# A change to a kernel

A Trainium2 kernel in raw Bass. Each change is traced through the code before it is run; then its result is given, and at the end why.

## The inputs

From the reference program:

~~~python
kernel_name = 'mk_decoder_preln_d1_seqx_r4_8e77e9'
~~~

The reference program's inputs, by name, type and shape:

~~~text
x: float32 [32, 128, 512]
ctx_1024: float32 [32, 128, 256]
fside_BxSx2_0: float32 [32, 128, 2]
L0_attn_Wq: float32 [512, 512]
L0_attn_Wk: float32 [512, 512]
L0_attn_Wv: float32 [512, 512]
L0_attn_Wo: float32 [512, 512]
L0_xattn_Wq: float32 [512, 512]
L0_xattn_Wkv: float32 [256, 1024]
L0_xattn_Wout: float32 [512, 512]
L0_xattn_bout: float32 [512]
L0_ffn_wq_gate: int32 [1408, 512]
L0_ffn_s_gate: float32 [1408]
L0_ffn_wq_up: int32 [1408, 512]
L0_ffn_s_up: float32 [1408]
L0_ffn_wq_down: int32 [512, 1408]
L0_ffn_s_down: float32 [512]
~~~

## The kernel

This version passes the check below. Parts that the changes do not touch are left out, as marked.

~~~python
import math
from contextlib import ExitStack, contextmanager
import numpy as np
import concourse.bass as bass
from concourse import mybir
P = 128
B = 32
D = 512
KT = D // P
CD = 256
CKT = CD // P
H1, DK1 = 16, 32
H2, DK2 = 32, 16
HID = 1408
HT = HID // P
G = 4
NS = H1 // G
NC = H2 // G
# ... lines 19 to 24 left out
HALF = 4
# ... lines 26 to 63 left out
PIECES = [(kind, j, min(2, HT - j)) for j in range(0, HT, 2) for kind in "gud"]
# ... lines 65 to 69 left out
def piece_source(n, wg, wu, wd):
    kind, j, m = PIECES[n]
# ... lines 72 to 74 left out
def piece_view(n, flat):
    kind, j, m = PIECES[n]
# ... lines 77 to 95 left out
def attention_phase(nc, fp32, fp32r, ALU, ACT, AX, x, ctx_in, pos, consts,
                    wq1, wk1, wv1, wo1, wq2, wkv2, wo2, bout, x2_dram, shared_f, shared, ident, mhalf_c, ffn):
    es = ExitStack()
    with es:
        def sb(name, shape, dt=fp32):
            return es.enter_context(nc.sbuf_tensor(name, shape, dt))
        def sem(name):
            return es.enter_context(nc.semaphore(name))
        WSRC = [("q1", wq1, KT, D), ("k1", wk1, KT, D), ("v1", wv1, KT, D), ("o1", wo1, KT, D),
                ("kv2", wkv2, CKT, 2 * D), ("q2", wq2, KT, D), ("o2", wo2, KT, D)]
        WHI = {n: shared[:, 2 * i, :].rearrange("p (k m) -> p k m", k=KT) for i, (n, _, _, _) in enumerate(WSRC[:3])}
        WLO = {n: shared[:, 2 * i + 1, :].rearrange("p (k m) -> p k m", k=KT) for i, (n, _, _, _) in enumerate(WSRC[:3])}
        LOADED = {n: shared_f[:, 2 * i + 1, :].rearrange("p (k m) -> p k m", k=KT) for i, (n, _, _, _) in enumerate(WSRC[:3])}
# ... lines 109 to 113 left out
        bout_b = sb("bout_b", [P, D])
        cos2 = sb("cos2", [P, B, DK2])
        sin2 = sb("sin2", [P, B, DK2])
        one_c = sb("one_c", [P, 1])
        xA, xB = sb("xA", [P, D]), sb("xB", [P, D])
        x1A, x1B, x2 = sb("x1A", [P, D]), sb("x1B", [P, D]), sb("x2", [P, D])
        z1, z2 = sb("z1", [P, D]), sb("z2", [P, D])
        z1T_h, z1T_l = sb("z1T_h", [P, KT, P], fp32r), sb("z1T_l", [P, KT, P], fp32r)
        z2T_h, z2T_l = sb("z2T_h", [P, KT, P], fp32r), sb("z2T_l", [P, KT, P], fp32r)
        cx = sb("cx", [P, CD])
        cxT_h, cxT_l = sb("cxT_h", [P, CKT, P], fp32r), sb("cxT_l", [P, CKT, P], fp32r)
        rope_buf = sb("rope_buf", [P, 8, D])
        RA = {n: rope_buf[:, j, :] for j, n in enumerate(("q1", "k1", "q2", "k2"))}
        RB = {n: rope_buf[:, 4 + j, :] for j, n in enumerate(("q1", "k1", "q2", "k2"))}
        qT1, kT1 = sb("qT1", [P, KT, P]), sb("kT1", [P, KT, P])
        qT2, kT2e, kT2o = sb("qT2", [P, KT, P]), sb("kT2e", [P, KT, P]), sb("kT2o", [P, KT, P])
        v1 = sb("v1", [P, D])
        v2e, v2o = sb("v2e", [P, H2 // 2, 2, DK2]), sb("v2o", [P, H2 // 2, 2, DK2])
        NP = 3
# ... lines 133 to 143 stand in the diff
        r0 = {n: sb(f"r0{n}", [P, 1]) for n in (1, 2)}
        nt = {n: sb(f"nt{n}", [P, 4]) for n in (1, 2)}
        fst, fmv = sb("fst", [P, TPB, 6]), sb("fmv", [P, TPB, 2])
        window = sb("range_window", [P, 3, WINDOW], mybir.dt.int32)
        rng, rng_col = sb("range_per_window", [P, TURNS]), sb("range_per_partition", [P, 1])
# ... lines 149 to 155 stand in the diff
        PA, PB, PC = bank[0], bank[1], bank[6]
        SC = [bank[2], bank[3]]
        TA, TB, TC = bank[4], bank[5], bank[7]
        TP = [TA, TB]
        FZ = [SC[0], SC[1], PA, PC]
# ... lines 161 to 166 left out
        mv_r = {n: sem(f"mean_var{n}_ready") for n in (1, 2)}
        ve_r = {n: sem(f"var_eps{n}_ready") for n in (1, 2)}
        rs_r = {n: sem(f"rough_rstd{n}_ready") for n in (1, 2)}
        z_r = {n: sem(f"z{n}_ready") for n in (1, 2)}
        zT_d = {n: sem(f"z{n}T_done") for n in (1, 2)}
        zT_hi = {n: sem(f"z{n}T_hi_ready") for n in (1, 2)}
        zT_lo = {n: sem(f"z{n}T_lo_ready") for n in (1, 2)}
        cxT_d, cxT_hi, cxT_lo = sem("ctxT_done"), sem("ctxT_hi_ready"), sem("ctxT_lo_ready")
        NAMES = ("q1", "k1", "q2", "k2")
        pj = {n: sem(f"proj_{n}_done") for n in NAMES + ("v1", "v2", "o1", "o2")}
        ab = {n: sem(f"rope_{n}_products") for n in NAMES}
        rot = {n: sem(f"rope_{n}_ready") for n in NAMES}
        rT_d = {n: sem(f"{n}_transposed") for n in NAMES}
        rT_r = {n: sem(f"{n}T_ready") for n in NAMES}
        v1_r, v2_r = sem("v1_ready"), sem("v2_ready")
# ... lines 182 to 192 stand in the diff
        dstep = sem("vector_small_step")
        aggr, masked = sem("vector_aggregates"), sem("scores_masked")
        f_xn, f_w = sem("ffn_x2_loaded"), [sem(f"ffn_piece{n}_loaded") for n in range(HEAD)]
        f_hi, f_lo = sem("ffn_piece_hi_ready"), sem("ffn_piece_lo_ready")
        f_mv, f_ve, f_rs, f_z = sem("ffn_mean_var_ready"), sem("ffn_var_eps_ready"), sem("ffn_rough_rstd_ready"), sem("ffn_z_ready")
# ... lines 198 to 201 left out
        def wait(eng, s, value):
            if not isinstance(value, int) or value > 0:
                eng.wait_ge(s, value)
        def chunks(sq, cq):
            return ([(1, c) for c in range(NS)] if sq is not None else []) + \
                   ([(2, c) for c in range(NC)] if cq is not None else [])
        def is_first(q):
            return isinstance(q, int) and q == 0
        def head(kind, c, j):
            return (P // DK1) * j + c if kind == 1 else (P // DK2) * j + c
        def first_chunk(cq, oq):
            if cq is None:
                return 0 if oq is None else (NS + NC) * B
            return NS + (NS + NC) * cq
        def first_pair(cq, oq):
            if cq is None:
                return 0 if oq is None else (NS + NC) // 2 * B
            return NS // 2 + (NS + NC) // 2 * cq
        def slots(cq):
            return 0 if cq is None else NS
        LT, LA = 2, 3
        STEPS = NS + NC + LA
# ... lines 224 to 228 left out
        DVE_ROPE_K2 = 13
# ... lines 230 to 250 left out
        def _(sp):
            sp.dma_start(xA[:, :], x[0, :, :]).then_inc(x_in, 16)
            sp.dma_start(pos_sb[:, :], pos).then_inc(pos_in, 16)
            for n, (name, src, k, m) in enumerate(WSRC):
                if n == 2:
                    sp.dma_start(cst[:, :], consts).then_inc(c_in, 16)
                    sp.dma_start(bout_b[:, :], bout.partition_broadcast(P)).then_inc(c_in, 16)
                sp.dma_start(whole(name), src.rearrange("(k p) n -> p k n", p=P)).then_inc(w_in[name], 16)
            def turn(sq, cq, nx, nz, oq):
# ... lines 260 to 263 left out
                if sq is not None:
                    wait(sp, cxT_d, sq)
                    sp.dma_start(cx[:, :], ctx_in[sq, :, :]).then_inc(cx_in, 16)
                    wait(sp, x1_r, sq)
                    sp.dma_start(xB[:, :], x[sq, :, :]).then_inc(xb_in, 16)
                if nz is not None:
                    sp.wait_ge(z_r[1], nz)
                    sp.dma_start(xA[:, :], x[nz, :, :]).then_inc(x_in, 16)
                if oq is not None:
                    sp.wait_ge(x2_r, oq + 1)
                    sp.dma_start(x2_dram[oq, :, :], x2[:, :]).then_inc(x2_out, 16)
            def load_ffn_head():
                sp.wait_ge(rng_p, 1)
                sp.dma_start(rng_line[:, :], rng_col[:, :]).then_inc(rng_row, 16)
                sp.wait_ge(pj["v1"], B)
                sp.wait_ge(x2_out, 16 * (B - 3))
# ... lines 280 to 284 left out
        def _(pool):
# ... lines 286 to 290 left out
            pool.memset(one_c[:, :], 1.0).then_inc(c_zero, 1)
# ... lines 292 to 295 left out
                               base=0, pattern=[[-1, P]], channel_multiplier=1).then_inc(c_ready, 1)
            def rough_rstd(n, q):
                pool.wait_ge(ve_r[n], q + 1)
                pool.tensor_tensor(r0[n][:, :], ve[n][:, :], mhalf_c[:, 0:1], ALU.pow).then_inc(rs_r[n], 1)
# ... lines 300 to 339 stand in the diff
                for name in names:
                    pool.wait_ge(w_hi, len(EARLY) + LATE.index(name) + 1)
                    pool.tensor_tensor(WLO[name][:, :, :], whole(name), WHI[name][:, :, :], ALU.subtract)\
                        .then_inc(w_lo["pool"], 1)
            rough_rstd(1, 0)
# ... lines 345 to 347 left out
        def _(pe):
            def transpose4(dst, src, k=KT):
                for j in range(k):
                    last = nc.tensor.transpose(dst[:, j * P:(j + 1) * P], src(j), ident[:, :])
                return last
            def project(dst, th, tl, name, k, cols=slice(0, D), lo_ready=None, fresh=False):
                hi, lo = WHI[name], WLO[name]
                if fresh:
                    if name in EARLY:
                        pe.wait_ge(w_lo["dve"], EARLY.index(name) + 1)
                    else:
                        pe.wait_ge(w_lo["pool"], LATE.index(name) + 1)
                n = 0
                for a, w in ((th, hi), (th, lo), (tl, hi)):
                    if a is tl and lo_ready is not None:
                        pe.wait_ge(*lo_ready)
                    for j in range(k):
                        last = nc.tensor.matmul(dst[:, :], a[:, j, :], w[:, j, cols],
                                                start=(n == 0), stop=(n == 3 * k - 1))
                        n += 1
                return last
            def scores(kind, c, slot, m):
                for j in range(G):
                    if kind == 1:
                        r, q, k = DK1 * c, qT1, kT1
                    else:
                        r, q, k = 2 * DK2 * (c // 2), qT2, (kT2e, kT2o)[c % 2]
# ... lines 375 to 377 left out
            def attend(kind, c, slot):
                for j in range(G):
                    if kind == 1:
                        r, dst, v = DK1 * c, PC, v1[:, head(1, c, j) * DK1:(head(1, c, j) + 1) * DK1]
                        start, stop = True, True
                    else:
                        pair = head(2, c, j) // 2
                        r, dst, v = 2 * DK2 * (c // 2), PB, (v2e, v2o)[c % 2][:, pair, :, :].rearrange("p a d -> p (a d)")
# ... lines 386 to 388 left out
                last.then_inc(av_d, 1)
            def columns(t):
                return lambda j: t[:, j * P:(j + 1) * P]
            def turn(sq, cq, nx, nz, oq):
                order = chunks(sq, cq)
                n0, s0, par = first_chunk(cq, oq), slots(cq), first_pair(cq, oq)
                has_s, has_c, has_n, has_o = sq is not None, cq is not None, nx is not None, oq is not None
                if has_n:
# ... lines 397 to 404 stand in the diff
                    project_q2(cq)
                for t in range(STEPS):
                    if t < len(order):
                        kind, c = order[t]
                        wait(pe, p_r, n0 + t - 1)
                        if kind == 1 and c == 0:
                            pe.wait_ge(rT_r["q1"], sq + 1)
# ... lines 412 to 430 stand in the diff
                            pe.wait_ge(ab["q2"], cq + 1)
                        else:
                            wait(pe, v1_r, nx)
                        project(PA, z1T_h, z1T_l, "q1", KT, lo_ready=(zT_lo[1], nx + 1), fresh=is_first(nx)).then_inc(pj["q1"], 1)
                    if t == 4 and has_n:
                        if has_o:
                            pe.wait_ge(x2_r, oq + 1)
                        else:
                            wait(pe, ab["k1"], nx)
                        project(PB, z1T_h, z1T_l, "k1", KT, fresh=is_first(nx)).then_inc(pj["k1"], 1)
                    if t == PE_CTX and has_s:
                        pe.wait_ge(cx_in, 16 * (sq + 1))
                        if has_c:
                            pe.wait_ge(rT_r["k2"], cq + 1)
                        transpose4(TC, columns(cx), CKT).then_inc(cxT_d, 1)
# ... lines 446 to 462 stand in the diff
                        pe.wait_ge(rT_r["q1"], nx + 1)
                        transpose4(TC, columns(RA["k1"])).then_inc(rT_d["k1"], 1)
                    if t == PE_K2 and has_s:
                        if has_n:
                            pe.wait_ge(v1_r, nx + 1)
                        elif has_c:
                            pe.wait_ge(ab["q2"], cq + 1)
                        project(PA, cxT_h, cxT_l, "kv2", CKT, slice(0, D), fresh=is_first(sq)).then_inc(pj["k2"], 1)
                    if t == PE_V2 and has_s:
                        pe.wait_ge(x1_r, sq + 1)
                        project(PC, cxT_h, cxT_l, "kv2", CKT, slice(D, 2 * D)).then_inc(pj["v2"], 1)
                    if t == PE_Z2 and has_s:
                        pe.wait_ge(z_r[2], sq + 1)
                        if has_n:
                            pe.wait_ge(rT_r["k1"], nx + 1)
# ... lines 478 to 484 stand in the diff
                            pe.wait_ge(zT_lo[1], nx + 1)
                        elif has_c:
                            pe.wait_ge(rT_r["q2"], cq + 1)
                        transpose4(TP[u % 2], lambda j, s=(s0 + u) % NP: prob[:, s, j, :]).then_inc(pT_d, 1)
                    if 0 <= t - LA < len(order):
                        u = t - LA
                        kind, c = order[u]
                        pe.wait_ge((pTe_r, pTo_r)[u % 2], par + u // 2 + 1)
                        if kind == 1 and c == 0:
                            pe.wait_ge(v1_r, sq + 1)
                            wait(pe, v2_r, sq)
                        if kind == 2 and c == 0:
                            pe.wait_ge(v2_r, cq + 1)
                            if has_n:
                                pe.wait_ge(ab["k1"], nx + 1)
                            elif has_o:
                                pe.wait_ge(x2_r, oq + 1)
                        attend(kind, c, (s0 + u) % NP)
            def transpose_ffn_head():
                pe.wait_ge(f_z, 1)
                for k in range(KT):
# ... lines 506 to 525 stand in the diff
                transpose4(TC, columns(RA["k2"])).then_inc(rT_d["k2"], 1)
            pe.wait_ge(c_ready, 2)
            schedule(turn, pe.Fori)
        @block.scalar
        def _(act):
# ... lines 531 to 533 left out
            def split_high(names):
                for name in names:
                    act.wait_ge(w_in[name], 16)
                    nc.scalar.activation(WHI[name][:, :, :], whole(name), ACT.Copy).then_inc(w_hi, 1)
            split_high(EARLY)
# ... lines 539 to 553 stand in the diff
                        nc.scalar.activation(ffn["zT_h"][:, k, :], FZ[k][:, :], ACT.Copy).then_inc(f_zTh, 1)
                if has_n:
                    act.wait_ge(zT_d[1], nx + 1)
                    wait(act, pj["v1"], nx)
                    nc.scalar.activation(flat(z1T_h), TA[:, :], ACT.Copy).then_inc(zT_hi[1], 1)
# ... lines 559 to 565 stand in the diff
                        nc.scalar.activation(flat(qT2), TB[:, :], ACT.Copy).then_inc(rT_r["q2"], 1)
# ... lines 567 to 583 stand in the diff
                        act.wait_ge(pT_d, n0 + u + 1)
                        wait(act, av_d, n0 + u - NP + 1)
                        nc.scalar.activation(probT[:, (s0 + u) % NP, :, :].rearrange("p g t -> p (g t)"),
                                             TP[1][:, :], ACT.Copy).then_inc(pTo_r, 1)
                    if t == READ_CTX and has_s:
# ... lines 589 to 596 stand in the diff
                    if t == READ_V1 and has_n:
                        act.wait_ge(pj["v1"], nx + 1)
                        if has_s:
                            act.wait_ge(av_d, n0 + NS)
                        nc.scalar.activation(v1[:, :], PA[:, :], ACT.Copy).then_inc(v1_r, 1)
                    if t == PE_Z2 and has_s:
                        act.wait_ge(zT_d[2], sq + 1)
                        nc.scalar.activation(flat(z2T_h), TC[:, :], ACT.Copy).then_inc(zT_hi[2], 1)
                if has_s:
                    act.wait_ge(pj["v2"], sq + 1)
                    act.wait_ge(av_d, n0 + len(order))
                    v2p = PC[:, :].rearrange("p (g a d) -> p g a d", a=2, d=DK2)
                    nc.scalar.activation(v2e[:, :, 0, :], v2p[:, :, 0, :], ACT.Copy)
                    nc.scalar.activation(v2o[:, :, 1, :], v2p[:, :, 1, :], ACT.Copy).then_inc(v2_r, 1)
            def split_ffn_head():
                for n in range(HEAD):
                    act.wait_ge(f_w[n], 16)
                    nc.scalar.activation(ffn["hi"][n], ffn["raw"][n], ACT.Copy, bias=-ZERO_POINT).then_inc(f_hi, 1)
            schedule(turn, act.Fori, after_last=split_ffn_head)
        @block.vector
        def _(dve):
# ... lines 618 to 622 left out
            pos_t = pos_sb[:, :].rearrange("p (b c) -> p b c", c=2)
            full_s = ang_s[:, :].rearrange("p (b c i) -> p b c i", b=B, c=2)
# ... lines 625 to 637 left out
            nc.vector.tensor_scalar(ang_c[:, :], ang_c[:, :], -1.0, math.pi / 2, ALU.mult, ALU.add).then_inc(tab, 1)
# ... lines 639 to 647 left out
            def flat(t):
                return t[:, :, :].rearrange("p k t -> p (k t)")
            def statistics(n, tile, q):
# ... lines 651 to 654 left out
                nc.vector.tensor_scalar(ve[n][:, :], mv[n][:, 1:2], EPS, None, ALU.add).then_inc(ve_r[n], 1)
            def normalise(n, tile, z, q):
# ... lines 657 to 662 left out
                wait(dve, zT_d[n], q)
                nc.vector.tensor_scalar(z[:, :], tile[:, :], mv[n][:, 0:1], t[:, 3:4], ALU.subtract, ALU.mult)\
                    .then_inc(z_r[n], 1)
            def rope(n, q, src, w, cos, sin, scale):
                h = D // w
                dve.wait_ge(pj[n], q + 1)
                wait(dve, rT_d[n], q)
                nc.vector.scalar_tensor_tensor(
                    out=RA[n][:, :].rearrange("p (h j) -> p h j", j=w), in0=src[:, :].rearrange("p (h j) -> p h j", j=w),
                    scalar=scale, in1=cos.to_broadcast([P, h, w]), op0=ALU.mult, op1=ALU.mult)
                for e in range(2):
                    last = nc.vector.scalar_tensor_tensor(
                        out=RB[n][:, :].rearrange("p (h j e) -> p h j e", j=w // 2, e=2)[:, :, :, e],
                        in0=src[:, :].rearrange("p (h j e) -> p h j e", j=w // 2, e=2)[:, :, :, 1 - e], scalar=scale,
                        in1=sin.rearrange("p o (j e) -> p o j e", e=2)[:, :, :, e].to_broadcast([P, h, w // 2]),
                        op0=ALU.mult, op1=ALU.mult)
                last.then_inc(ab[n], 1)
            def ffn_statistics():
# ... lines 681 to 688 left out
                nc.vector.tensor_scalar(fve[:, :], fmv[:, :, 1], EPS, None, ALU.add).then_inc(f_ve, 1)
            def ffn_normalise():
                dve.wait_ge(f_rs, 1)
                link(nc.vector.tensor_tensor(fnt[:, 0, :], fve[:, :], fr0[:, :], ALU.mult))
                link(nc.vector.tensor_tensor(fnt[:, 1, :], fnt[:, 0, :], fr0[:, :], ALU.mult))
                link(nc.vector.tensor_scalar(fnt[:, 2, :], fnt[:, 1, :], -0.5, 1.5, ALU.mult, ALU.add))
                link(nc.vector.tensor_tensor(fnt[:, 3, :], fnt[:, 2, :], fr0[:, :], ALU.mult))
                for s in range(TPB):
                    last = nc.vector.tensor_scalar(ffn["xn"][:, s, :], ffn["xn"][:, s, :], fmv[:, s, 0:1], fnt[:, 3, s:s + 1],
                                                   ALU.subtract, ALU.mult)
# ... lines 699 to 711 stand in the diff
                order = chunks(sq, cq)
                n0, s0 = first_chunk(cq, oq), slots(cq)
                has_s, has_c, has_n, has_o = sq is not None, cq is not None, nx is not None, oq is not None
                m0 = NS * sq if has_s else None
                in_loop = has_c and not isinstance(cq, int)
                if in_loop:
                    small["base"], small["n"] = small["n"] - 2 * LOOP_STEPS + LOOP_STEPS * cq, 0
                if has_n:
# ... lines 720 to 726 stand in the diff
                        nc.vector.tensor_tensor(ffn["zT_l"][:, k, :], FZ[k][:, :], ffn["zT_h"][:, k, :], ALU.subtract).then_inc(f_zTl, 1)
                if has_c and not has_s:
                    rope("q2", cq, PA, DK2, cos2[:, bass.ds(cq, 1), :], sin2[:, bass.ds(cq, 1), :], DK2 ** -0.5)
                    ffn_statistics()
                for t in range(STEPS):
                    if t == (3 if has_s else 0) and has_c:
                        dve.wait_ge(rT_d["k2"], cq + 1)
                        nc.vector.tensor_scalar(flat(kT2e), TC[:, :], even, None, ALU.mult)
                        nc.vector.tensor_scalar(flat(kT2o), TC[:, :], odd, None, ALU.mult).then_inc(rT_r["k2"], 1)
                    if t < len(order):
                        s = (s0 + t) % NP
                        dve.wait_ge(s_done, n0 + t + 1)
                        wait(dve, p_r, n0 + t - NP + 1)
                        scored = SC[t % 2][:, :].rearrange("p (g k) -> p g k", g=G)
                        if order[t][0] == 1:
                            wait(dve, pT_d, n0 + t - NP + 1)
                            nc.vector.tensor_tensor(prob[:, s, :, :], scored, causal[:, :].unsqueeze(1).to_broadcast([P, G, P]),
                                                    ALU.add).then_inc(masked, 1)
                            dve.wait_ge(masked, m0 + t + 1)
# ... lines 746 to 751 stand in the diff
                        wait(dve, av_d, n0 + u - NP + 1)
# ... lines 753 to 759 stand in the diff
                        dve.wait_ge(pj["o2"], oq + 1)
                        dve.wait_ge(x1b_r, oq + 1)
                        wait(dve, x2_out, 16 * oq)
                        nc.vector.tensor_tensor(x2[:, :], PB[:, :], x1B[:, :], ALU.add).then_inc(x2_r, 1)
                    if t == DVE_RANGE and in_loop:
                        dve.wait_ge(rng_in, 48 * (cq - 1))
                        nc.vector.tensor_reduce(out=rng[:, bass.ds(cq - 2, 1)], in_=window[:, :, :].rearrange("p a n -> p (a n)"),
                                                op=ALU.max, axis=AX, apply_absolute_value=True).then_inc(rng_r, 1)
                    if t == DVE_FFN_NORM and has_c and not has_s:
# ... lines 769 to 778 stand in the diff
                        dve.wait_ge(cxT_hi, sq + 1)
                        low(cxT_l, TC[:, 0:CD], cxT_h, cxT_lo)
                    if t == 5 and nz is not None:
# ... lines 782 to 790 stand in the diff
                        dve.wait_ge(pj["o1"], sq + 1)
                        dve.wait_ge(xb_in, 16 * (sq + 1))
                        wait(dve, x1b_r, sq)
                        nc.vector.tensor_tensor(x1A[:, :], PC[:, :], xB[:, :], ALU.add).then_inc(x1_r, 1)
                        dve.wait_ge(x1_r, sq + 1)
                        statistics(2, x1A, sq)
                    if t == DVE_NORM2 and has_s:
                        normalise(2, x1A, z2, sq)
                    if t == DVE_ROPE_K2 and has_s:
                        rope("k2", sq, PA, DK2, cos2[:, bass.ds(sq, 1), :], sin2[:, bass.ds(sq, 1), :], 1.0)
                    if t == 11 and has_n:
                        dve.wait_ge(rT_d["k1"], nx + 1)
                        nc.vector.tensor_copy(flat(kT1), TC[:, :]).then_inc(rT_r["k1"], 1)
# ... lines 804 to 813 stand in the diff
            LOOP_STEPS = 8
            dve.wait_ge(x_in, 16)
            statistics(1, xA, 0)
            normalise(1, xA, z1, 0)
            for n, name in enumerate(EARLY):
                dve.wait_ge(w_hi, n + 1)
                nc.vector.tensor_tensor(WLO[name][:, :, :], whole(name), WHI[name][:, :, :], ALU.subtract)\
# ... lines 821 to 831 left out
            def split_ffn_head():
# ... lines 833 to 836 left out
                for n in range(HEAD):
                    dve.wait_ge(f_hi, n + 1)
                    nc.vector.scalar_tensor_tensor(out=ffn["lo"][n], in0=ffn["raw"][n], scalar=ZERO_POINT, in1=ffn["hi"][n],
                                                   op0=ALU.subtract, op1=ALU.subtract).then_inc(f_lo, 1)
# ... lines 841 to 843 left out
def ffn_phase(nc, fp32, fp32r, i32, ALU, ACT, x2_dram, wg, sg, wu, su, wd, sd, out, ident, mhalf, ffn):
    es = ExitStack()
    with es:
        def sb(name, shape, dt=fp32):
            return es.enter_context(nc.sbuf_tensor(name, shape, dt))
        def sem(name):
            return es.enter_context(nc.semaphore(name))
# ... lines 851 to 870 left out
        bank = [es.enter_context(nc.psum_tensor(f"fbank{n}", [P, 512], fp32)) for n in range(8)]
# ... lines 872 to 887 left out
        def wait(eng, s, value):
            if not isinstance(value, int) or value > 0:
                eng.wait_ge(s, value)
# ... lines 891 to 898 left out
        def _(sp):
# ... lines 900 to 906 left out
            sp.wait_ge(ffn["x2_out"], 16 * B)
            def program(nb, nx, first):
                wait(sp, stored, 16 * nb)
                sp.dma_start(xr[:, :, :], block_rows(x2_dram, nb)).then_inc(xr_in, 16)
                if nx is not None:
                    wait(sp, zT_d, KT * nb)
# ... lines 913 to 920 left out
        def _(pool):
            def rough_rstd(q):
                pool.wait_ge(ve_r, q + 1)
                pool.tensor_tensor(r0[:, :], ve[:, :], mhalf[:, :], ALU.pow).then_inc(rs_r, 1)
            def program(nb, nx, first):
# ... lines 926 to 928 left out
                for s in range(TPB):
                    pool.wait_ge(ys_r, TPB * nb + s + 1)
                    pool.tensor_tensor(xr[:, s, :], xr[:, s, :], ys[s % 2][:, :], ALU.add).then_inc(y_r, 1)
            schedule(program, pool.Fori)
        @block.tensor
        def _(pe):
            def hidden(dst, kind, j, nb, low):
# ... lines 936 to 940 left out
                for w, z in passes:
                    if z is zT_l and j == 0:
                        wait(pe, zT_lr, KT * nb)
# ... lines 944 to 948 left out
            def down(j, nb, low):
# ... lines 950 to 953 left out
                if j == 0:
                    wait(pe, ys_r, TPB * nb)
# ... lines 956 to 965 left out
            def program(nb, nx, first, low):
                w_split = w_lo if low else w_hi
                wait(pe, zT_hr, KT * nb)
                for j in range(HT):
                    if j >= 2:
                        pe.wait_ge(sil_r, HT * nb + j - 1)
                    elif not first:
                        pe.wait_ge(zT_lr, KT * nb - 1 - j)
                    if first:
                        wait(pe, w_split, 3 * (j // 2) + 1 - HEAD)
                    hidden(GT[j % 2], "g", j, nb, low).then_inc(g_d, 1)
                    if j >= 2:
                        pe.wait_ge(h_r, HT * nb + j - 1)
                    elif j == 0:
                        wait(pe, zT_lr, KT * nb)
                    if first:
                        wait(pe, w_split, 3 * (j // 2) + 2 - HEAD)
                    hidden(UP[j % 2], "u", j, nb, low).then_inc(u_d, 1)
# ... lines 984 to 989 left out
                    if j >= 1:
                        if first:
                            wait(pe, w_split, 3 * ((j - 1) // 2) + 3 - HEAD)
# ... lines 993 to 1009 left out
        def _(act):
            def split_hi(n):
                act.wait_ge(w_in[n], 16)
                nc.scalar.activation(hi[n], raw[n], ACT.Copy, bias=-ZERO_POINT).then_inc(w_hi, 1)
            def zT_high(k, nb):
                act.wait_ge(zT_d, KT * nb + k + 1)
                nc.scalar.activation(zT_h[:, k, :], TZ[k][:, :], ACT.Copy).then_inc(zT_hr, 1)
            def program(nb, nx, first):
                for j in range(HT):
# ... lines 1019 to 1025 left out
                    else:
                        wait(act, dn_d, HT * nb)
                    nc.scalar.activation(h_h[j % 2][:, :], h[j % 2][:, :], ACT.Copy).then_inc(hh_r, 1)
# ... lines 1029 to 1037 left out
        def _(dve):
            def split_lo(n):
                dve.wait_ge(w_hi, n - HEAD + 1)
                nc.vector.scalar_tensor_tensor(out=lo[n], in0=raw[n], scalar=ZERO_POINT, in1=hi[n],
                                               op0=ALU.subtract, op1=ALU.subtract).then_inc(w_lo, 1)
            NSTEP = 4
            def statistics(q):
# ... lines 1045 to 1054 left out
                nc.vector.tensor_scalar(ve[:, :], mv[:, :, 1], EPS, None, ALU.add).then_inc(ve_r, 1)
            def normalise(q):
                dve.wait_ge(rs_r, q + 1)
                nc.vector.tensor_tensor(nt[:, 0, :], ve[:, :], r0[:, :], ALU.mult).then_inc(dstep, 1)
                dve.wait_ge(dstep, NSTEP * q + 2)
                nc.vector.tensor_tensor(nt[:, 1, :], nt[:, 0, :], r0[:, :], ALU.mult).then_inc(dstep, 1)
                dve.wait_ge(dstep, NSTEP * q + 3)
                nc.vector.tensor_scalar(nt[:, 2, :], nt[:, 1, :], -0.5, 1.5, ALU.mult, ALU.add).then_inc(dstep, 1)
                dve.wait_ge(dstep, NSTEP * q + 4)
                nc.vector.tensor_tensor(nt[:, 3, :], nt[:, 2, :], r0[:, :], ALU.mult).then_inc(rstd_r, 1)
# ... lines 1065 to 1069 left out
            def zT_low(k, q):
                dve.wait_ge(zT_hr, KT * q + k + 1)
                nc.vector.tensor_tensor(zT_l[:, k, :], TZ[k][:, :], zT_h[:, k, :], ALU.subtract).then_inc(zT_lr, 1)
            def program(nb, nx, first):
                for j in range(HT):
# ... lines 1075 to 1078 left out
                    nc.vector.scalar_tensor_tensor(out=h[j % 2][:, :], in0=UP[j % 2][:, :], scalar=su_c[:, j:j + 1],
                                                   in1=sil[j % 2][:, :], op0=ALU.mult, op1=ALU.mult).then_inc(h_r, 1)
                    dve.wait_ge(hh_r, HT * nb + j + 1)
                    nc.vector.tensor_tensor(h_l[j % 2][:, :], h[j % 2][:, :], h_h[j % 2][:, :], ALU.subtract).then_inc(hl_r, 1)
# ... lines 1083 to 1093 left out
                for s in range(TPB):
                    if s >= 2:
                        dve.wait_ge(y_r, TPB * nb + s - 1)
                    else:
                        wait(dve, y_r, TPB * nb)
                    nc.vector.tensor_tensor(ys[s % 2][:, :], DN[s][:, :], sd_b[:, :], ALU.mult).then_inc(ys_r, 1)
# ... lines 1100 to 1125 left out
~~~

## The check

Each version is built for the chip and then run in the instruction-level simulator with its race detector on. The run must end, and the outputs must be finite and agree with the reference within bounds. A version can fail by a data race, a semaphore race, a deadlock, NaN or inf, wrong values, a read of memory that it has not written, or a refusal by the build. The simulator fills memory that was never written with NaN and refuses most reads of bytes that still belong to an earlier tile.

## Change 1, to the kernel above

~~~diff
--- before.py
+++ after.py
@@ -133,11 +133,9 @@
         prob = sb("prob", [P, NP, G, P])
         probT = sb("probT", [P, NP, G, P])
         nmax = sb("nmax", [P, NP, G])
-        rsum1, rsum2 = sb("rsum1", [P, H1]), sb("rsum2", [P, H2])
-        rinv1, rinv2 = sb("rinv1", [P, H1]), sb("rinv2", [P, H2])
-        rbc1, rbc2 = sb("rbc1", [P, H1, DK1]), sb("rbc2", [P, H2, DK2])
-        rT1, rT2 = sb("rT1", [P, D]), sb("rT2", [P, D])
-        cn, cn_h, cn_l = sb("cn", [P, KT, P]), sb("cn_h", [P, KT, P], fp32r), sb("cn_l", [P, KT, P], fp32r)
+        rsum, rinv = sb("rsum", [P, NP, G]), sb("rinv", [P, NP, G])
+        scratch = sb("scratch", [P, D])
+        cn_h, cn_l = sb("cn_h", [P, KT, P], fp32r), sb("cn_l", [P, KT, P], fp32r)
         st = {n: sb(f"st{n}", [P, 6]) for n in (1, 2)}
         mv = {n: sb(f"mv{n}", [P, 2]) for n in (1, 2)}
         ve = {n: sb(f"ve{n}", [P, 1]) for n in (1, 2)}
@@ -149,7 +147,7 @@
         rng_line, rng_max = sb("range_line", [1, P]), sb("range_max", [1, 1])
         fve, fr0, fnt = sb("fve", [P, TPB]), sb("fr0", [P, TPB]), sb("fnt", [P, 4, TPB])
         ang_s, ang_c = z2[:, 0:B * 2 * HALF], z2[:, B * 2 * HALF:2 * B * 2 * HALF]
-        turns_sb, pos_sb = rT2[:, 0:B * 2 * HALF], rT2[:, B * 2 * HALF:B * 2 * HALF + 2 * B]
+        turns_sb, pos_sb = scratch[:, 0:B * 2 * HALF], scratch[:, B * 2 * HALF:B * 2 * HALF + 2 * B]
         def whole(name):
             return LOADED[name][:, :, :]
         bank = [es.enter_context(nc.psum_tensor(f"bank{n}", [P, 512], fp32)) for n in range(8)]
@@ -182,11 +180,7 @@
         s_done, nmax_r, p_r = sem("scores_done"), sem("nmax_ready"), sem("prob_ready")
         pT_d, pTe_r, pTo_r = sem("probT_done"), sem("probT_even_ready"), sem("probT_odd_ready")
         av_d = sem("attn_out_done")
-        ri_r = {n: sem(f"rinv{n}_ready") for n in (1, 2)}
-        rb_r = {n: sem(f"rinv{n}_spread") for n in (1, 2)}
-        ri_d = {n: sem(f"rinv{n}T_done") for n in (1, 2)}
-        riT_r = {n: sem(f"rinv{n}T_ready") for n in (1, 2)}
-        cn_r = {n: sem(f"ctxn{n}_ready") for n in (1, 2)}
+        ri_r, pn_r = sem("rinv_ready"), sem("prob_normalised")
         cn_hi = {n: sem(f"ctxn{n}_hi_ready") for n in (1, 2)}
         cn_lo = {n: sem(f"ctxn{n}_lo_ready") for n in (1, 2)}
         x1_r, x1b_r, x2_r, x2_out = sem("x1_ready"), sem("x1_bout_ready"), sem("x2_ready"), ffn["x2_out"]
@@ -300,40 +294,36 @@
             def rope_sum(n, q):
                 wait(pool, ab[n], q + 1)
                 pool.tensor_tensor(RA[n][:, :], RA[n][:, :], RB[n][:, :], ALU.add).then_inc(rot[n], 1)
-            def spread(n, q, r, tile, h, w):
-                wait(pool, ri_d[n], q)
-                pool.wait_ge(ri_r[n], q + 1)
-                pool.tensor_tensor(tile[:, :, :], r[:, :].unsqueeze(2).to_broadcast([P, h, w]),
-                                   one_c[:, :].unsqueeze(2).to_broadcast([P, h, w]), ALU.mult).then_inc(rb_r[n], 1)
-            def ctx_low(n, q):
-                pool.wait_ge(cn_r[n], q + 1)
-                pool.tensor_tensor(cn_l[:, :, :], cn[:, :, :], cn_h[:, :, :], ALU.subtract).then_inc(cn_lo[n], 1)
+            def scale_prob(n0, s0, t):
+                s = (s0 + t) % NP
+                pool.wait_ge(ri_r, n0 + t + 1)
+                pool.tensor_tensor(prob[:, s, :, :], prob[:, s, :, :], rinv[:, s, :].unsqueeze(2).to_broadcast([P, G, P]),
+                                   ALU.mult).then_inc(pn_r, 1)
             def turn(sq, cq, nx, nz, oq):
-                if oq is not None:
-                    ctx_low(2, oq)
+                order = chunks(sq, cq)
+                n0, s0 = first_chunk(cq, oq), slots(cq)
                 if cq is not None:
                     rope_sum("q2", cq)
                     if sq is None:
                         pool.wait_ge(f_ve, 1)
                         pool.tensor_tensor(fr0[:, :], fve[:, :], mhalf_c[:, :], ALU.pow).then_inc(f_rs, 1)
-                    pool.wait_ge(x1_r, cq + 1)
-                    wait(pool, x2_r, cq)
-                    pool.tensor_tensor(x1B[:, :], x1A[:, :], bout_b[:, :], ALU.add).then_inc(x1b_r, 1)
-                if nx is not None:
-                    rope_sum("q1", nx)
-                if sq is not None:
-                    spread(1, sq, rinv1, rbc1, H1, DK1)
-                if nx is not None:
-                    rope_sum("k1", nx)
-                if nz is not None:
-                    rough_rstd(1, nz)
-                if sq is not None:
-                    ctx_low(1, sq)
-                    rough_rstd(2, sq)
-                if cq is not None:
-                    spread(2, cq, rinv2, rbc2, H2, DK2)
-                if sq is not None:
-                    rope_sum("k2", sq)
+                for t in range(STEPS):
+                    if t == 3 and nx is not None:
+                        rope_sum("q1", nx)
+                    if t == 4 and nx is not None:
+                        rope_sum("k1", nx)
+                    if t == 5 and nz is not None:
+                        rough_rstd(1, nz)
+                    if t == 8 and sq is not None:
+                        rough_rstd(2, sq)
+                    if 0 <= t - 1 < len(order):
+                        scale_prob(n0, s0, t - 1)
+                    if t == 1 and cq is not None:
+                        pool.wait_ge(x1_r, cq + 1)
+                        wait(pool, x2_r, cq)
+                        pool.tensor_tensor(x1B[:, :], x1A[:, :], bout_b[:, :], ALU.add).then_inc(x1b_r, 1)
+                    if t == DVE_ROPE_K2 and sq is not None:
+                        rope_sum("k2", sq)
                 if is_first(nx):
                     split_low(LATE)
             def split_low(names):
@@ -397,8 +387,6 @@
                     pe.wait_ge(z_r[1], nx + 1)
                     wait(pe, pTe_r, par)
                     transpose4(TA, columns(z1)).then_inc(zT_d[1], 1)
-                if has_o and not has_s:
-                    transpose_rinv2(oq, par)
                 if not (has_s or has_c or has_n):
                     transpose_ffn_head()
                 if has_c and not has_s:
@@ -412,19 +400,17 @@
                             pe.wait_ge(rT_r["k1"], sq + 1)
                         if kind == 2 and c == 0:
                             if not has_s:
-                                transpose_q2_k2(cq, par, has_o)
+                                transpose_q2_k2(cq, par)
                             pe.wait_ge(rT_r["q2"], cq + 1)
                             pe.wait_ge(rT_r["k2"], cq + 1)
                         scores(kind, c, (s0 + t) % NP, t % 2)
-                    if t == 0 and has_o and has_s:
-                        transpose_rinv2(oq, par)
                     if t == 0 and has_c and has_s:
                         project_q2(cq)
                     if t == PE_O2 and has_o:
-                        pe.wait_ge(cn_r[2], oq + 1)
+                        pe.wait_ge(cn_hi[2], oq + 1)
                         project(PB, cn_h, cn_l, "o2", KT, lo_ready=(cn_lo[2], oq + 1), fresh=is_first(oq)).then_inc(pj["o2"], 1)
                     if t == 2 and has_c and has_s:
-                        transpose_q2_k2(cq, par, has_o)
+                        transpose_q2_k2(cq, par)
                     if t == 3 and has_n:
                         pe.wait_ge(zT_hi[1], nx + 1)
                         if has_c:
@@ -446,17 +432,13 @@
                     if t == 6 and has_n:
                         pe.wait_ge(ab["q1"], nx + 1)
                         project(PA, z1T_h, z1T_l, "v1", KT, fresh=is_first(nx)).then_inc(pj["v1"], 1)
-                    if t == 6 and has_s:
-                        pe.wait_ge(rb_r[1], sq + 1)
-                        pe.wait_ge(cxT_lo, sq + 1)
-                        transpose4(TC, columns(rbc1[:, :, :].rearrange("p h d -> p (h d)"))).then_inc(ri_d[1], 1)
                     if t == 8 and has_s:
-                        pe.wait_ge(cn_r[1], sq + 1)
+                        pe.wait_ge(cn_hi[1], sq + 1)
                         project(PC, cn_h, cn_l, "o1", KT, lo_ready=(cn_lo[1], sq + 1), fresh=is_first(sq)).then_inc(pj["o1"], 1)
                     if t == 9 and has_n:
                         pe.wait_ge(rot["q1"], nx + 1)
                         if has_s:
-                            pe.wait_ge(riT_r[1], sq + 1)
+                            pe.wait_ge(cxT_lo, sq + 1)
                         transpose4(TC, columns(RA["q1"])).then_inc(rT_d["q1"], 1)
                     if t == 11 and has_n:
                         pe.wait_ge(rot["k1"], nx + 1)
@@ -478,7 +460,7 @@
                         transpose4(TC, columns(z2)).then_inc(zT_d[2], 1)
                     if 0 <= t - LT < len(order):
                         u = t - LT
-                        pe.wait_ge(p_r, n0 + u + 1)
+                        pe.wait_ge(pn_r, n0 + u + 1)
                         if u >= 2:
                             pe.wait_ge((pTe_r, pTo_r)[u % 2], par + u // 2)
                         elif u == 0 and has_n:
@@ -506,20 +488,13 @@
                     for s in range(TPB):
                         last = nc.tensor.transpose(FZ[k][:, s * P:(s + 1) * P], ffn["xn"][:, s, k * P:(k + 1) * P], ident[:, :])
                     last.then_inc(f_zT, 1)
-            def transpose_rinv2(oq, par):
-                pe.wait_ge(rb_r[2], oq + 1)
-                pe.wait_ge(pTo_r, par)
-                transpose4(TB, columns(rbc2[:, :, :].rearrange("p h d -> p (h d)"))).then_inc(ri_d[2], 1)
             def project_q2(cq):
                 pe.wait_ge(zT_hi[2], cq + 1)
                 pe.wait_ge(ab["k2"], cq + 1)
                 project(PA, z2T_h, z2T_l, "q2", KT, lo_ready=(zT_lo[2], cq + 1), fresh=is_first(cq)).then_inc(pj["q2"], 1)
-            def transpose_q2_k2(cq, par, has_o):
+            def transpose_q2_k2(cq, par):
                 pe.wait_ge(rot["q2"], cq + 1)
-                if has_o:
-                    pe.wait_ge(riT_r[2], cq)
-                else:
-                    wait(pe, pTo_r, par)
+                wait(pe, pTo_r, par)
                 transpose4(TB, columns(RA["q2"])).then_inc(rT_d["q2"], 1)
                 pe.wait_ge(rot["k2"], cq + 1)
                 pe.wait_ge(zT_lo[2], cq + 1)
@@ -539,15 +514,16 @@
             act.wait_ge(c_ready, 2)
             def flat(t):
                 return t[:, :, :].rearrange("p k t -> p (k t)")
-            def copy_rinv2(oq):
-                act.wait_ge(ri_d[2], oq + 1)
-                nc.scalar.activation(rT2[:, :], TB[:, :], ACT.Copy).then_inc(riT_r[2], 1)
+            def cross_out_high(oq, sq, n0):
+                act.wait_ge(av_d, n0)
+                wait(act, pj["o1"], B if sq is None else sq)
+                nc.scalar.activation(flat(cn_h), PB[:, :], ACT.Copy).then_inc(cn_hi[2], 1)
             def turn(sq, cq, nx, nz, oq):
                 order = chunks(sq, cq)
                 n0, s0 = first_chunk(cq, oq), slots(cq)
                 has_s, has_c, has_n, has_o = sq is not None, cq is not None, nx is not None, oq is not None
                 if has_o and not has_s:
-                    copy_rinv2(oq)
+                    cross_out_high(oq, sq, n0)
                 if not (has_s or has_c or has_n):
                     for k in range(KT):
                         act.wait_ge(f_zT, k + 1)
@@ -559,7 +535,7 @@
                 if is_first(nx):
                     split_high(LATE)
                 if has_o and has_s:
-                    copy_rinv2(oq)
+                    cross_out_high(oq, sq, n0)
                 for t in range(STEPS):
                     if t == (READ_Q2 if has_s else 0) and has_c:
                         act.wait_ge(rT_d["q2"], cq + 1)
@@ -567,17 +543,15 @@
                     if t < len(order):
                         s = (s0 + t) % NP
                         kind, c = order[t]
-                        rs = (rsum1, rsum2)[kind - 1]
                         act.wait_ge(nmax_r, n0 + t + 1)
-                        if c == 0:
-                            wait(act, ri_r[kind], (sq, cq)[kind - 1])
+                        wait(act, ri_r, n0 + t - NP + 1)
                         if kind == 2:
                             wait(act, pT_d, n0 + t - NP + 1)
                         for j in range(G):
                             src = prob[:, s, j, :] if kind == 1 else SC[t % 2][:, j * P:(j + 1) * P]
                             last = nc.scalar.activation(prob[:, s, j, :], src, ACT.Exp,
                                                         bias=nmax[:, s, j:j + 1],
-                                                        accum_out=rs[:, head(kind, c, j):head(kind, c, j) + 1])
+                                                        accum_out=rsum[:, s, j:j + 1])
                         last.then_inc(p_r, 1)
                     u = t - LT
                     if 0 <= u < len(order) and u % 2 == 1:
@@ -589,8 +563,10 @@
                         act.wait_ge(cxT_d, sq + 1)
                         nc.scalar.activation(flat(cxT_h), TC[:, 0:CD], ACT.Copy).then_inc(cxT_hi, 1)
                     if t == 6 and has_s:
-                        act.wait_ge(ri_d[1], sq + 1)
-                        nc.scalar.activation(rT1[:, :], TC[:, :], ACT.Copy).then_inc(riT_r[1], 1)
+                        act.wait_ge(av_d, n0 + NS)
+                        if has_o:
+                            act.wait_ge(pj["o2"], oq + 1)
+                        nc.scalar.activation(flat(cn_h), PC[:, :], ACT.Copy).then_inc(cn_hi[1], 1)
                     if t == 9 and has_n:
                         act.wait_ge(rT_d["q1"], nx + 1)
                         nc.scalar.activation(flat(qT1), TC[:, :], ACT.Copy).then_inc(rT_r["q1"], 1)
@@ -699,13 +675,9 @@
                 last.then_inc(f_z, 1)
             cos1, sin1 = cst[:, 0:DK1].unsqueeze(1), cst[:, DK1:2 * DK1].unsqueeze(1)
             even, odd = cst[:, 2 * DK1:2 * DK1 + 1], cst[:, 2 * DK1 + 1:2 * DK1 + 2]
-            def normalise_ctx(n, src, r):
-                nc.vector.tensor_tensor(flat(cn_h), src[:, :], r[:, :], ALU.mult).then_inc(cn_hi[n], 1)
-                nc.vector.tensor_tensor(flat(cn), src[:, :], r[:, :], ALU.mult).then_inc(cn_r[n], 1)
-            def cross_out(oq, n0):
-                dve.wait_ge(riT_r[2], oq + 1)
-                dve.wait_ge(av_d, n0)
-                normalise_ctx(2, PB, rT2)
+            def cross_out(oq):
+                dve.wait_ge(cn_hi[2], oq + 1)
+                low(cn_l, PB[:, :], cn_h, cn_lo[2])
             def low(dst, src, hi, s):
                 nc.vector.tensor_tensor(flat(dst), src, flat(hi), ALU.subtract).then_inc(s, 1)
             def turn(sq, cq, nx, nz, oq):
@@ -720,7 +692,7 @@
                     dve.wait_ge(zT_hi[1], nx + 1)
                     low(z1T_l, TA[:, :], z1T_h, zT_lo[1])
                 if has_o and not has_s:
-                    cross_out(oq, n0)
+                    cross_out(oq)
                 if not (has_s or has_c or has_n):
                     for k in range(KT):
                         dve.wait_ge(f_zTh, k + 1)
@@ -746,6 +718,11 @@
                             scored = prob[:, s, :, :]
                         nc.vector.tensor_reduce(out=nmax[:, s, :], in_=scored, op=ALU.max, axis=AX, negate=True)\
                             .then_inc(nmax_r, 1)
+                    if 0 <= t - 1 < len(order):
+                        s = (s0 + t - 1) % NP
+                        dve.wait_ge(p_r, n0 + t)
+                        wait(dve, pn_r, n0 + t - NP)
+                        nc.vector.reciprocal(rinv[:, s, :], rsum[:, s, :]).then_inc(ri_r, 1)
                     u = t - LT
                     if 0 <= u < len(order) and u % 2 == 0:
                         dve.wait_ge(pT_d, n0 + u + 1)
@@ -753,7 +730,7 @@
                         nc.vector.tensor_copy(probT[:, (s0 + u) % NP, :, :].rearrange("p g t -> p (g t)"),
                                               TP[0][:, :]).then_inc(pTe_r, 1)
                     if t == 0 and has_o and has_s:
-                        cross_out(oq, n0)
+                        cross_out(oq)
                     if t == 0 and has_c and has_s:
                         rope("q2", cq, PA, DK2, cos2[:, bass.ds(cq, 1), :], sin2[:, bass.ds(cq, 1), :], DK2 ** -0.5)
                     if t == PE_O2 and has_o:
@@ -769,10 +746,6 @@
                         ffn_normalise()
                     if t == 3 and has_n:
                         rope("q1", nx, PA, DK1, cos1, sin1, DK1 ** -0.5)
-                    if t == 4 and has_s:
-                        dve.wait_ge(p_r, n0 + NS)
-                        wait(dve, rb_r[1], sq)
-                        nc.vector.reciprocal(rinv1[:, :], rsum1[:, :]).then_inc(ri_r[1], 1)
                     if t == 4 and has_n:
                         rope("k1", nx, PB, DK1, cos1, sin1, 1.0)
                     if t == READ_CTX and has_s:
@@ -782,9 +755,8 @@
                         dve.wait_ge(x_in, 16 * (nz + 1))
                         statistics(1, xA, nz)
                     if t == 6 and has_s:
-                        dve.wait_ge(riT_r[1], sq + 1)
-                        dve.wait_ge(av_d, n0 + NS)
-                        normalise_ctx(1, PC, rT1)
+                        dve.wait_ge(cn_hi[1], sq + 1)
+                        low(cn_l, PC[:, :], cn_h, cn_lo[1])
                     if t == 7 and nz is not None:
                         normalise(1, xA, z1, nz)
                     if t == 8 and has_s:
@@ -804,10 +776,6 @@
                     if t == PE_Z2 and has_s:
                         dve.wait_ge(zT_hi[2], sq + 1)
                         low(z2T_l, TC[:, :], z2T_h, zT_lo[2])
-                    if t == STEPS - LA and has_c:
-                        dve.wait_ge(p_r, n0 + len(order))
-                        wait(dve, rb_r[2], cq)
-                        nc.vector.reciprocal(rinv2[:, :], rsum2[:, :]).then_inc(ri_r[2], 1)
                 if in_loop:
                     assert small["n"] == LOOP_STEPS
                     small["base"], small["n"] = 0, before["n"] + LOOP_STEPS * (B - 5)
~~~

### Trace

1. Hunks, in order.
- h1: drops rsum1/2, rinv1/2, rbc1/2, rT1/2 and cn. Adds rsum and rinv [P,3,4], and scratch [P,512].
- h2: turns_sb and pos_sb move from rT2 to scratch.
- h3: drops ri_r[n], rb_r, ri_d, riT_r and cn_r; adds scalar ri_r and pn_r.
- h4: Pool loses spread and ctx_low and gains scale_prob. Its turn becomes a loop over STEPS.
- h5-h6: PE loses the rinv transposes. o2 and o1 now wait on cn_hi instead of cn_r, and the q1 transpose waits on cxT_lo.
- h7: PE's prob transpose waits on pn_r. transpose_q2_k2 waits on pTo_r.
- h8-h10: ACT writes cn_h from PB (cross_out_high) or from PC at t=6. Exp accumulates into rsum[:, s, j] and waits on ri_r.
- h11-h15: DVE computes cn_l = bank - cn_h by `low`, and takes one reciprocal per chunk after the row maximum.

2. Space. Removed per partition: rsum and rinv 384 B, rbc1/2 2048+4096 B, rT1/2 4096 B, cn 2048 B. Added: 96 B and 2048 B. The footprint shrinks. scratch is 512 columns: turns_sb uses 256 and pos_sb 64, so both fit, and the DMA into pos_sb writes it under the same alias.

3. rsum slots, NP=3. Exp for chunk t writes rsum slot (s0+t)%3, whose last reader is the reciprocal of chunk t-3. `wait(act, ri_r, n0 + t - NP + 1)` counts exactly that one: with n0=0 and t=3 it is ri_r>=1, chunk 0. The reciprocal of chunk t-1 waits `p_r, n0 + t`, which is the exp of chunk t-1. The counts match.

4. rinv slots. The reciprocal at t=4 (chunk 3, slot 0) waits `pn_r, n0 + t - NP` = 1, the scale of chunk 0. Pool reads rinv after `ri_r, n0 + t + 1`. In a middle turn with cq=2, n0 = 4+12*2 = 28 and s0=4: chunk 0 of the turn is global chunk 28 and its slot is 4%3=1. 28%3=1 as well, so slots and counts agree across turns.

5. prob. Exp writes it, Pool scales it in place after ri_r (hence after p_r), and PE transposes after `pn_r, n0 + u + 1`. Rewriting a slot waits pT_d for chunk t-3 on DVE (masked scores) or on ACT (kind 2), and that transpose followed the scaling. The operands of scale_prob are all SBUF, so Pool touches no PSUM. In-place elementwise work stays within each core's own partitions.

6. Can the Pool loop deadlock? Scaling of chunk t-1 at step t needs the DVE reciprocal of step t, while PE wants it at step t+1. At t=1, x1B waits `x2_r, cq`, after scale_prob for chunk 0, so PE's step 2 transpose is supplied. rope_sum q1 at t=3 waits for DVE's step 3, which waits for PE's step 3 projection; PE's step 3 transpose needs only chunk 1, scaled at Pool step 2. rough_rstd(2) at t=8 follows DVE's step 8 statistics, which need o1, issued at PE t=8 ahead of that step's transpose. ACT at t=6 waits av_d n0+4, the attend of chunk 3 at PE t=6, whose probT was copied by ACT at t=5. No cycle appears in the printed lines; PE_O2's value is left out.

7. cn_h reuse. ACT at t=6 overwrites cn_h after `pj["o2"], oq + 1`. For sq=1 there is no oq, and the earlier reader is o1 of sq=0. The wait av_d>=n0+NS is met only by attends that PE issued after that o1, and the Trainium skill's TensorE page states that matmuls complete in program order. cross_out_high waits pj["o1"]. Each o1 and o2 also waited on cn_lo, which covers DVE's reads of cn_h.

8. TC after the removed block. The q1 transpose at t=9 now waits cxT_lo, DVE's last read of the context transpose in TC. The removed riT_r wait guarded only a transpose that no longer exists.

9. Bank PC around o1. The old order was two DVE reads of PC, the second incrementing cn_r, and PE waited for cn_r before writing PC. Pool then formed cn_l from SBUF cn, so no PSUM read was left. Now ACT reads PC and increments cn_hi[1]. DVE waits for it and runs `low(cn_l, PC[:, :], cn_h, cn_lo[1])`, a second read of PC. PE at t=8 waits `cn_hi[1], sq + 1` and calls `project(PC, cn_h, cn_l, "o1", ...)`. Is lo_ready waited on before the first write? No: `if a is tl and lo_ready is not None` applies only to the third pass. With k=KT=4, eight matmuls, the first with start=True over all of PC, come before that wait.

10. Could some other PE wait cover DVE's step 6 read? For 12 chunks, scores at t=8 wait p_r n0+7, chunk 6; its nmax comes early in DVE step 6, before `low`. PE's t=7 transpose u=5 waits pn_r n0+6, chunk 5, whose reciprocal precedes `low` in DVE step 6. Attend u=4 at t=7 waits pTe_r for chunk 4, a copy also made before `low`. At sq=0 there are only four chunks, and even fewer waits. A fresh "o1" waits a weight-split semaphore of Pool or DVE work done outside this step; neither follows this `low`. The v1 projection waits ab["q1"], from DVE step 3. No printed wait closes it; cn_hi[1] releases both DVE and PE from the same ACT completion.

11. Bank PB has the same shape: ACT's cn_hi[2] releases `low(cn_l, PB[:, :], ...)` on DVE, while PE's o2 waits cn_hi[2], and when fresh a weight-split semaphore, before eight matmuls into PB. With has_s, rot["q2"] would follow the DVE read, but transpose_q2_k2 stands after the PE_O2 block at t=2. PE_O2 is not shown, so this second case depends on its value.

12. Effect. PE writes and DVE reads the same bytes of PC with nothing ordering them. The Trainium skill's PSUM page says that a TensorE write and a VectorE read on one bank × quadrant at once raise PSUM_COLLISION, and that guards go by bank × quadrant, not by address. The missing edge exists on every schedule, already at sq=0. Wrong values in cn_l would be a consequence, met later than the race detector's report. Space, slot counts and progress all closed, so the forecast is a data race on PC between DVE's `low` and PE's o1 projection.

Verdict before the run: it fails with a data race (chance of passing: 6 in 100).

### Result

The version failed with a data race.

~~~text
PsumBankConflict: PSUM bank conflict (core 0): PE WRITE(bank6) and the earlier DVE READ(bank6) both use PSUM bank 6, partitions 0-31, and nothing orders them: the earlier instruction is DVE instruction #67 and engine PE is only synchronized with DVE instructions through #62.
Prior Instruction I-3495 : DVE TensorTensor wait:S[ctxn1_hi_ready]>=1 out=[dt.float32r@cn_l_set:[[512, 128], [1, 512]]] in=[dt.float32@bank6_set:[[512, 128], [1, 512]], dt.float32r@cn_h_set:[[512, 128], [1, 512]]] op=AluOpType.subtract  update:S[ctxn1_lo_ready]++1
Current Instruction I-630 :  PE Matmult wait:S[w_lo_late_ready]>=1 out=[dt.float32@bank6_set:[[512, 128], [1, 512]]] in=[dt.float32r@w_o1_hi_set:[[2048, 128], [1, 512]], dt.float32r@cn_h_set:[[512, 128], [1, 128]]] start_tensor_calc=True stop_tensor_calc=False tile_size=(128, 128) tile_position=(0, 0) 
~~~

## Trying a fix

Step 9 found it: bank6 is PC, DVE instruction #67 (I-3495) is `low`, I-630 is o1's opening matmul, and PE knows DVE only through #62. PE must wait for `cn_lo[1]` before o1; step 11's PB twin needs `cn_lo[2]` before o2.

~~~diff
--- before.py
+++ after.py
@@ -408,5 +408,5 @@
                         project_q2(cq)
                     if t == PE_O2 and has_o:
-                        pe.wait_ge(cn_hi[2], oq + 1)
+                        pe.wait_ge(cn_lo[2], oq + 1)
                         project(PB, cn_h, cn_l, "o2", KT, lo_ready=(cn_lo[2], oq + 1), fresh=is_first(oq)).then_inc(pj["o2"], 1)
                     if t == 2 and has_c and has_s:
@@ -434,5 +434,5 @@
                         project(PA, z1T_h, z1T_l, "v1", KT, fresh=is_first(nx)).then_inc(pj["v1"], 1)
                     if t == 8 and has_s:
-                        pe.wait_ge(cn_hi[1], sq + 1)
+                        pe.wait_ge(cn_lo[1], sq + 1)
                         project(PC, cn_h, cn_l, "o1", KT, lo_ready=(cn_lo[1], sq + 1), fresh=is_first(sq)).then_inc(pj["o1"], 1)
                     if t == 9 and has_n:
~~~

Each `cn_lo` increment follows DVE's bank read, and that read follows ACT's `cn_hi`, so the one wait also covers `cn_h`. The counts are those `lo_ready` already used. No new cycle arises: only eight matmuls and a possible weight wait stood between the old and new places, and `low` needs neither. The remaining risk is a second race uncovered by the removed transposes; cxT_l, TC, TB and cn_h appear covered by other waits. A pass is likely. Chance of passing: 84 in 100.

The patched version passed the check.

The run confirms that waiting on `cn_lo` before the first matmul of o1 and o2 ends the reported conflict; the patched version was not run on a chip. This is a cure: DVE's finished bank read now orders PE's write. The eight matmuls per projection that could overlap `low` now follow it; that overlap was the fault. The PB edit was not tested alone, so it is not proven. Both `lo_ready` arguments are now redundant.

## Why change 1 failed

The rule that decides the case is in the message and on the Trainium skill's PSUM page: accesses of two engines to one bank and quadrant must be ordered. Before the change PE waited on `cn_r[1]`, which the second DVE read of PC incremented, and Pool formed `cn_l` from SBUF. On a chip, per that page, an overlap raises PSUM_COLLISION and corrupts reads. No chip run is shown.

The trace in hindsight. Steps 9 and 10 decided it: the matmuls stand before the `cn_lo` wait, and the other PE waits reach only DVE work issued before `low`. The recounts hold: 28 and slot 1 in step 4, chunks 6, 5 and 4 in step 10. Step 2 is false in one size: `rbc2` is [P, H2, DK2], 32 × 16 fp32 values, so 2048 B per partition and not 4096; the footprint still shrinks. Step 1's hunk labels are off from h5 on: the diff has twenty hunks, with PE in h5 to h9, ACT in h10 to h13 and DVE in h14 to h20. Neither slip touches the verdict.

Step 11 is false in "this second case depends on its value". That holds in turns with sq. In a turn with only oq there are no chunks, and `f_z` belongs to earlier DVE work, so no printed PE wait follows `low` on PB whatever PE_O2 is (not run). The patched version closes this case too, by its wait on `cn_lo[2]`.

The failing run is at sq=0 (`ctxn1_hi_ready>=1`) and bears out that the fresh `w_lo` wait does not cover the read. Step 6 left PE_O2 open, and its progress argument is supported by the passing run.

To carry over. When a change makes a second engine read a PSUM bank after the first evacuation, check that the next matmul into that bank and quadrant is ordered, from its first pass on, after every such read. A wait on the reader's semaphore does this, and so does a wait on an increment attached to a later compute instruction of the same engine. A wait placed before a later pass guards the operand, not the bank.
